# A change to a kernel

A Trainium2 kernel in raw Bass. Each change is traced through the code before it is run; then its result is given, and at the end why.

## The inputs

From the reference program:

~~~python
kernel_name = 'mk_early_fusion_d2_tok_img768_r4_f1f5f2'
~~~

The reference program's inputs, by name, type and shape:

~~~text
x: float32 [16, 3, 96, 96]
txt: float32 [16, 512, 192]
L0_tok_ln_w: float32 [3, 96, 96]
L0_tok_ln_b: float32 [3, 96, 96]
L0_tok_conv_w: float32 [3, 3, 1, 1]
L0_tok_conv_b: float32 [3]
L0_tok_proj_w: float32 [192, 768]
L0_tok_proj_b: float32 [192]
L0_tok_pos_emb: float32 [1, 36, 192]
L0_attn_W_qkv: float32 [192, 576]
L0_attn_W_proj: float32 [192, 192]
L0_attn_b_proj: float32 [192]
L0_attn_proj_mat: float32 [44, 16]
L0_ffn_Wqk: float32 [192, 384]
L0_ffn_bqk: float32 [384]
L0_ffn_Wv: float32 [3, 192, 64]
L0_ffn_bv: float32 [3, 64]
L0_ffn_conv_w: float32 [64, 1, 3]
L0_ffn_conv_b: float32 [64]
L0_ffn_glob: float32 [4, 64]
L0_ffn_pos_bias: float32 [64, 64]
L0_ffn_Wg1: float32 [192, 32]
L0_ffn_bg1: float32 [32]
L0_ffn_Wg2: float32 [32, 3]
L0_ffn_bg2: float32 [3]
L0_ffn_Wp: float32 [192, 192]
L0_ffn_bp: float32 [192]
L1_attn_wq: float32 [192, 192]
L1_attn_bq: float32 [192]
L1_attn_wk: float32 [192, 192]
L1_attn_bk: float32 [192]
L1_attn_wv: float32 [192, 192]
L1_attn_bv: float32 [192]
L1_attn_wo: float32 [192, 192]
L1_attn_bo: float32 [192]
L1_attn_th1_w: float32 [12, 12]
L1_attn_th1_b: float32 [12]
L1_attn_th2_w: float32 [12, 12]
L1_attn_th2_b: float32 [12]
L1_ffn_Ws: float32 [192, 9]
L1_ffn_bs: float32 [9]
L1_ffn_W1: float32 [9, 192, 768]
L1_ffn_b1: float32 [9, 768]
L1_ffn_W2: float32 [9, 768, 192]
L1_ffn_b2: float32 [9, 192]
~~~

## The kernel

This version passes the check below. Parts that the changes do not touch are left out, as marked.

~~~python
from contextlib import ExitStack
import concourse.bass as bass
from concourse import mybir
from concourse.alu_op_type import AluOpType as ALU
ACT = mybir.ActivationFunctionType
AX = mybir.AxisListType
F32, I32, U32 = mybir.dt.float32, mybir.dt.int32, mybir.dt.uint32
B = 16
IMG, PATCH, CH = 96, 16, 3
SIDE = IMG // PATCH
NPATCH = SIDE * SIDE
PIX = CH * PATCH * PATCH
NTXT = 512
N = NPATCH + NTXT
R = 110
T = 5
NP = R * T
LAST = N - R * (T - 1)
D = 192
C = 96
KC = D // C
H = 12
HD = D // H
# ... lines 24 to 32 left out
SLOT_TILES = (B * N + E1 * (SL - 1)) // SL
NEG = -1.0e30
QT = 10
QG = 9
NG = 5
GQ = QT * QG
NTILE = NP // QT
QL = NTILE - NG * QG
QH = QT // 2
HQ = H * QH
MR = 64 + HQ + 1
SB = 3
PC = 64
NC = D // PC
HG = H // 4
QB = (4, 6, 0)
KB = 2
# ... lines 50 to 55 stand in the diff
    def __init__(self, nc, name, per, primed=False):
        self.sem, self.per, self.first = nc.alloc_semaphore(name), per, int(primed)
    def prime(self, eng):
        eng.sem_inc(self.sem, self.per)
    def now(self, turn, k):
        return turn * self.per + (self.first * self.per + k)
    def before(self, turn, k):
        assert self.first and k >= 1
        return turn * self.per + k
class Count:
    def __init__(self, nc, name, first=0):
        self.sem, self.first = nc.alloc_semaphore(name), first
    def prime(self, eng):
        eng.sem_inc(self.sem, self.first)
    def at(self, base, k):
# ... lines 71 to 88 left out
def setup(k, A):
# ... lines 90 to 92 left out
    k.ident = nc.alloc_sbuf_tensor("ident", [128, 128], F32)
# ... lines 94 to 96 left out
    k.PS = nc.alloc_psum_tensor("PS", [128, 8, 512], F32)
def early_weights(k, pf_ctx, ga_ctx):
    nc = k.nc
    def sb(ctx, name, shape):
        return ctx.enter_context(nc.sbuf_tensor("w_" + name, shape, F32, side="right"))
# ... lines 102 to 104 left out
    ga.wv = sb(ga_ctx, "ga_wv", [C + 1, KC, D])
    ga.wg1 = sb(ga_ctx, "ga_wg1", [C + 1, KC, HID])
    ga.wg2 = sb(ga_ctx, "ga_wg2", [PC + HID, 2 * E0])
# ... lines 108 to 114 left out
    pf.own34 = sb(pf_ctx, "pf_own34", [2 * M, 2 * (HD + 1)])
    pf.epsrow = sb(pf_ctx, "pf_epsrow", [2 * M + 1, 2 * M])
    pf.eps = sb(pf_ctx, "pf_eps", [128, 1])
def late_weights(k, ctx):
    nc = k.nc
    def sb(name, shape):
        return ctx.enter_context(nc.sbuf_tensor("w_" + name, shape, F32))
    k.th = Core()
    th = k.th
    th.wq = sb("th_wq", [C + 1, KC, NC, PC])
    th.wk = sb("th_wk", [C + 1, KC, D])
    th.wv = sb("th_wv", [C + 1, KC, D])
# ... lines 127 to 129 left out
    th.b1 = sb("th_b1", [MR, 1])
    th.one = sb("th_one", [128, 2])
    th.mix = sb("th_mix", [MR, H, QH])
def text(k, eng, A, images, landed):
# ... lines 134 to 137 left out
    for t in range(1, T):
        n0 = t * R - NPATCH
        eng.dma_start(k.X[0:rows(t), b0 * T + t:b1 * T:T, :], txt[n0:n0 + rows(t)]).then_inc(landed, 16)
def patch_tokens(k, A):
    nc, X, PS = k.nc, k.X, k.PS
    KP = PIX // 128
# ... lines 144 to 146 left out
    with ExitStack() as ctx:
        def sb(name, shape):
            return ctx.enter_context(nc.sbuf_tensor("tk_" + name, shape, F32))
        feat = sb("feat", [C, HM])
        wqk = sb("wqk", [C, KC, 2 * D])
        wT = sb("wT", [C, 2, KC, NC, 2 * PC])
        own = sb("own", [2 * M, 2])
        projT = sb("projT", [128, KP, D])
        weff = sb("weff", [128, KP, D])
        cw = sb("cw", [128, CH * CH])
        cb = sb("cb", [128, CH])
        cbw = sb("cbw", [128, KP, W3])
# ... lines 159 to 165 left out
        xT = sb("xT", [128, 2, KP, W3])
# ... lines 167 to 174 left out
        def sem(name):
            return nc.alloc_semaphore("tk_" + name)
# ... lines 177 to 185 left out
        HC, PAIRS, HV = H // KC, H // 2, HD + 1
        PW = 2 * M + 1
        pieces = A["L0_attn_W_qkv"].rearrange("(c p) n -> p c n", p=PC)
        pf = k.pf
        with nc.Block() as block:
            def take_turned(act, g):
# ... lines 192 to 195 left out
                act.activation(xT[:, g % 2].rearrange("p (a q) n -> p a (q n)", a=2), PS[:, bank:bank + 2, 0:KP // 2 * W3], ACT.Copy) \
# ... lines 197 to 201 left out
            def product(pe, g):
# ... lines 203 to 205 left out
                for q in range(KP):
                    ins = pe.matmul(PS[0:W3, 4 + g % 2, 0:D], xT[:, g % 2, q, :], weff[:, q, :], start=q == 0, stop=q == KP - 1)
                ins.then_inc(prod, 1)
            @block.sync
            def _(sp):
                sp.dma_start(wqk[:], chunked(A["L0_attn_W_qkv"])[:, :, 0:2 * D]).then_inc(wqk_in, 16)
                sp.wait_ge(ez, 1)
                for h in range(HC):
                    sp.dma_start(feat[h * HD:(h + 1) * HD, h * M:(h + 1) * M], A["attn_proj_matT"]).then_inc(feat_in, 16)
# ... lines 215 to 219 left out
                for j in range(G3):
                    s = slice(j * NPATCH, (j + 1) * NPATCH)
                    sp.dma_start(posb[s], A["L0_tok_pos_emb"][0]).then_inc(w_in, 16)
                for j in range(G3):
                    s = slice(j * NPATCH, (j + 1) * NPATCH)
                    sp.dma_start(lnw[s], A["tok_ln_w_patches"]).then_inc(ln_in, 16)
                    sp.dma_start(lnb[s], A["tok_ln_b_patches"]).then_inc(ln_in, 16)
                for a in range(2):
                    sp.dma_start(pf.wK[a * PC:(a + 1) * PC, :, HM:HM + D], pieces[:, :, (1 + a) * D:(2 + a) * D]).then_inc(pf_in, 16)
                    sp.dma_start(pf.wQ[a * PC:(a + 1) * PC, :, HM:HM + C], pieces[:, :, a * C:(a + 1) * C]).then_inc(pf_in, 16)
# ... lines 230 to 237 left out
            def _(act):
# ... lines 239 to 249 left out
                for q in range(2):
                    w, sign = ((pf.wQ, 0.5), (pf.wK, -0.5))[q]
                    for a in range(2):
                        act.wait_ge(folded, 2 * q + a + 1)
                        s = slice(a * PC, (a + 1) * PC)
                        act.activation(w[s, :, 0:HM], PS[s, 3 * a:3 * a + 3, 0:HM], ACT.Copy, scale=sign).then_inc(folded_in, 1)
# ... lines 256 to 265 left out
            def _(pool):
# ... lines 267 to 269 left out
                pool.memset(k.ident[:], 0.0).then_inc(filled, 1)
# ... lines 271 to 400 left out
class Norm:
# ... lines 402 to 404 left out
        def sb(n, shape):
            return ctx.enter_context(nc.sbuf_tensor(name + n, shape, F32))
# ... lines 407 to 411 left out
        self.xT = sb("xT", [C + 1, KC, NP])
# ... lines 413 to 439 left out
    def pe(self, pe, b):
        PS, ident = self.k.PS, self.k.ident
        for t in range(T):
            pe.wait_ge(self.xn_ready.sem, self.xn_ready.now(b, t + 1))
            for c in range(KC):
                bank, at = (c, t * R) if t < T - 1 else (2, c * R)
# ... lines 446 to 448 left out
    def act(self, act, b):
        PS, W = self.k.PS, (T - 1) * R
        for c in range(KC):
            act.wait_ge(self.turned.sem, self.turned.now(b, c + 1))
            act.activation(self.xT[0:C, c, 0:W], PS[0:C, c, 0:W], ACT.Copy).then_inc(self.xT_ready.sem, 1)
# ... lines 454 to 456 left out
def kin(c):
    return C + 1 if c == KC - 1 else C
def performer(k, A):
    nc, X, PS, ident = k.nc, k.X, k.PS, k.ident
    EPS, HC, PAIRS = 1e-4, H // KC, H // 2
    HALF = 0.125 ** 0.5
    NT = B * T
# ... lines 464 to 471 left out
    with ExitStack() as ctx:
        def sb(name, shape):
            return ctx.enter_context(nc.sbuf_tensor("pf_" + name, shape, F32))
# ... lines 475 to 479 left out
        xT = sb("xT", [128, 3, NC, NP])
# ... lines 481 to 503 left out
        def sem(name):
            return nc.alloc_semaphore("pf_" + name)
# ... lines 506 to 516 left out
        filled, ready, gm, gsub, gexp = (sem(n) for n in ("filled", "ready", "gm", "gsub", "gexp"))
# ... lines 518 to 532 left out
        with nc.Block() as block:
            @block.sync
            def _(sp):
# ... lines 536 to 551 left out
                for e in range(E0):
                    sp.dma_start(ga.wv[0:C, :, e * HD0:(e + 1) * HD0], chunked(A["L0_ffn_Wv"][e])).then_inc(ga_in, 16)
                    sp.dma_start(ga.wv[C:C + 1, KC - 1, e * HD0:(e + 1) * HD0], row(A["L0_ffn_bv"][e])).then_inc(ga_in, 16)
                sp.dma_start(ga.wg1[0:C], chunked(A["L0_ffn_Wg1"])).then_inc(ga_in, 16)
                sp.dma_start(ga.wg1[C:C + 1, KC - 1, :], row(A["L0_ffn_bg1"])).then_inc(ga_in, 16)
                for i in range(2):
                    e = slice(i * E0, (i + 1) * E0)
                    sp.dma_start(ga.wg2[i * PC:i * PC + HID, e], A["L0_ffn_Wg2"]).then_inc(ga_in, 16)
# ... lines 560 to 565 left out
                for b in range(B):
# ... lines 567 to 569 left out
                    sp.dma_start(spill[b], xT[0:PC, b % 3].rearrange("p c n -> p (c n)")).then_inc(spilled[b % 3], 16)
# ... lines 571 to 779 left out
            def _(act):
                def take(u):
                    if u < NT:
# ... lines 783 to 787 left out
                        act.activation(xT[:, slot(u), :, cols(u)], PS[:, XB + u % 2, 0:NC * R].rearrange("p (c n) -> p c n", c=NC),
                                       ACT.Copy).then_inc(xT_in, 1)
                def keys(u):
# ... lines 791 to 800 left out
                    act.activation(sq[:, u % 4, :], PS[0:R, p, HM:HM + D], ACT.Square, scale=HALF).then_inc(ksq, 1)
# ... lines 802 to 809 left out
                for s in range(KSTEPS):
                    u0, u1 = 2 * s, 2 * s + 1
                    for b in images_at(s, LAG - 2):
                        act.wait_ge(warg, b + 1)
                        act.activation(w[:, b], w[:, b], ACT.Exp, scale=-1.0).then_inc(wexp, 1)
# ... lines 815 to 829 left out
                act.activation(scale[:], scale[:], ACT.Exp).then_inc(gexp, 1)
                def square(u):
# ... lines 832 to 835 left out
                    act.activation(sq[:, u % 4, :].rearrange("p (a n) -> p a n", a=2), PS[0:R, p:p + 2, HM:HM + C], ACT.Square,
                                   scale=HALF).then_inc(qsq, 1)
                def raise_queries(u):
                    act.wait_ge(qsub, u + 1)
                    act.activation(f[:, u % 4, :], f[:, u % 4, :], ACT.Exp).then_inc(qexp, 1)
# ... lines 841 to 970 left out
def gated_attention(k, A):
    nc, X, PS, ident = k.nc, k.X, k.PS, k.ident
    SCALE = HD0 ** -0.5
    HALF = NP // 2
# ... lines 975 to 980 left out
    with ExitStack() as ctx:
        def sb(name, shape):
            return ctx.enter_context(nc.sbuf_tensor("ga_" + name, shape, F32))
        wqk, wv, wg1, wg2, wpa, wpb, cw, cb = (k.ga.wqk, k.ga.wv, k.ga.wg1, k.ga.wg2, k.ga.wpa, k.ga.wpb, k.ga.cw, k.ga.cb)
# ... lines 985 to 988 left out
        blank, drawn, mixed, th_in = (nc.alloc_semaphore("ga_" + n) for n in ("blank", "drawn", "mixed", "th_in"))
# ... lines 990 to 995 left out
        xT = sb("xT", [C + 1, 2, KC, NP])
# ... lines 997 to 1015 left out
        P = sb("P", [R, 4, 2, NP])
# ... lines 1017 to 1019 left out
        def sem(name):
            return nc.alloc_semaphore("ga_" + name)
        ready = sem("ready")
# ... lines 1023 to 1043 left out
        def scores(n, u):
            t = place(n)[1]
            at = 512 * bank_of(n, u)
# ... lines 1047 to 1065 left out
        count = 0
# ... lines 1067 to 1090 left out
        with nc.Block() as block:
            @block.sync
            def _(sp):
                for c in range(NC):
                    sp.dma_start(th.wq[0:C, :, c, :], chunked(A["attn1_wqT"])[:, :, c * PC:(c + 1) * PC]).then_inc(th_in, 16)
                    sp.dma_start(th.wq[C:C + 1, KC - 1, c, :], row(A["L1_attn_bq"])[:, c * PC:(c + 1) * PC]).then_inc(th_in, 16)
# ... lines 1097 to 1107 left out
                for h in range(H):
                    for s in range(2):
                        p = s * 64 + h * QH
                        sp.dma_start(th2[p:p + QH, :], A["attn1_th2_wT"][h:h + 1].broadcast_to([QH, H])).then_inc(th_in, 16)
                        sp.dma_start(th.b1[p:p + QH, :], row(A["L1_attn_th1_b"])[:, h:h + 1].broadcast_to([QH, 1])).then_inc(th_in, 16)
                for h in range(H - 4, H):
                    sp.dma_start(th.wo[h % 4 * 32:h % 4 * 32 + HD, 1, :], A["attn1_woT"][h * HD:(h + 1) * HD, :]).then_inc(th_in, 16)
                sp.dma_start(th.wo[:, 0, :], A["attn1_woT"][0:128, :]).then_inc(th_in, 16)
                for s in range(2):
                    sp.dma_start(th2[s * 64 + HQ:s * 64 + HQ + 1, :], row(A["L1_attn_th2_b"])).then_inc(th_in, 16)
                sp.dma_start(th.wo[HD:HD + 1, 1, :], row(A["L1_attn_bo"])).then_inc(th_in, 16)
                sp.wait_ge(th_in, NTH)
            @block.gpsimd
            def _(pool):
# ... lines 1122 to 1126 left out
                def convolve(p, i, part):
# ... lines 1128 to 1131 left out
                    if part == 0:
# ... lines 1133 to 1139 left out
                        pool.tensor_scalar(side[:, 0], src[:, 0:N], cw[:, 0:1], None, ALU.mult).then_inc(convd, 1)
# ... lines 1141 to 1147 left out
                pool.memset(xT[C:C + 1], 1.0).then_inc(ready, 1)
                pool.wait_ge(ready, 1)
                power(0)
                pool.wait_ge(powed, 1)
                pool.memset(q01[:, :, :, 0:1], 0.0).then_inc(ready, 1)
                pool.wait_ge(ready, 2)
                pool.memset(q01[:, :, :, N + 1:NP + 2], 0.0).then_inc(ready, 1)
                pool.wait_ge(ready, 3)
                pool.memset(qc[:, :, :, N:NP], 0.0).then_inc(ready, 1)
                pool.wait_ge(ready, 4)
                pool.memset(q2[:, :, N:NP], 0.0).then_inc(ready, 1)
                pool.wait_ge(ready, 5)
                pool.wait_ge(xn_in, 2 * T)
                pool.memset(g1[HID:PC], 0.0).then_inc(ready, 1)
                pool.wait_ge(ready, 6)
                pool.memset(g1[HID:HID + 1], 1.0).then_inc(ready, 1)
                pool.wait_ge(ready, 7)
                pool.memset(c2[HD0:HD0 + 1], 1.0).then_inc(ready, 1)
                pool.wait_ge(ready, 8)
# ... lines 1167 to 1172 left out
                pool.affine_select(out=d3[:, 0:H, :], in_=d3[:, 0:H, :], compare_op=ALU.not_equal, fill=1.0, base=0,
                                   pattern=[[-QH, H], [-1, QH]], channel_multiplier=1).then_inc(drawn, 1)
# ... lines 1175 to 1177 left out
                pool.affine_select(out=d3[:, 0:H, :], in_=d3[:, 0:H, :], compare_op=ALU.not_equal, fill=1.0, base=-64,
                                   pattern=[[-QH, H], [-1, QH]], channel_multiplier=1).then_inc(drawn, 1)
                pool.wait_ge(drawn, 5)
                for s in range(2):
                    pool.affine_select(out=d3[:, H, :], in_=d3[:, H, :], compare_op=ALU.not_equal, fill=float(N),
                                       base=-(64 * s + HQ), pattern=[[0, QH]], channel_multiplier=1).then_inc(drawn, 1)
# ... lines 1184 to 1200 left out
            def _(dve):
# ... lines 1202 to 1224 left out
                def take(n, piece):
# ... lines 1226 to 1229 left out
                    if kind == "E":
# ... lines 1231 to 1236 left out
                        dve.tensor_copy(k2[half, p % 2, j * HALF:j * HALF + nn], PS[HD0:128, bank, 0:nn]).then_inc(taken[m % 2], 1)
# ... lines 1238 to 1249 left out
                def gates_first(p):
# ... lines 1251 to 1253 left out
                    def done(ins, at):
                        ins.then_inc(gate, 1)
                        dve.wait_ge(gate, base + at)
# ... lines 1257 to 1265 left out
                def gates_last(p):
# ... lines 1267 to 1269 left out
                    def done(ins, at):
                        ins.then_inc(gate, 1)
                        dve.wait_ge(gate, base + at)
# ... lines 1273 to 1353 left out
            def _(act):
                def take(n, piece):
# ... lines 1356 to 1364 left out
                    if kind == "X":
                        tiles = 2 if j < 2 else 1
                        at = 2 * j * R
# ... lines 1368 to 1388 left out
                for n in range(FIRST, END):
                    s, p = n % STEP, n // STEP
                    ps = pieces(n)
                    if s == 9 and p + 1 < PAIRS:
                        wait_taken(act, (p + 1, ("L", 0, 0)))
                        act.activation(ge[:], gd[:], ACT.Exp).then_inc(gexp, 1)
                    for u in range(2):
                        m = n - TURN
                        if 0 <= m < NS:
# ... lines 1398 to 1402 left out
                            act.activation(PT[:, m % 2, u, 0:tiles, :], PS[0:R, TB, 0:tiles * R].rearrange("p (t n) -> p t n", n=R),
                                           ACT.Copy).then_inc(turned_in, 1)
                        if 0 <= n < NS:
# ... lines 1406 to 1409 left out
                            act.activation(P[:, n % 4, u, 0:keys(t)], scores(n, u), ACT.Exp, bias=nmx[:, n % 4, u:u + 1],
# ... lines 1411 to 1415 left out
                    if s == 10 and p + 1 < PAIRS:
                        act.wait_ge(gate, 15 * (p + 1) + 8)
                        act.activation(ge[:], gd[:], ACT.Exp).then_inc(gexp, 1)
                    if late(n):
# ... lines 1420 to 1422 left out
                        act.activation(PT[0:LAST, m % 2, :, T - 1, :], PS[0:LAST, MISC[i % 2], 0:2 * R]
                                       .rearrange("p (u n) -> p u n", u=2), ACT.Copy).then_inc(taken[i % 2], 1)
            @block.tensor
            def _(pe):
# ... lines 1427 to 1430 left out
                def give(n, piece):
# ... lines 1432 to 1435 left out
                    at = slice(j * HALF, (j + 1) * HALF)
                    tiles = range(2 * j, min(2 * j + 2, T))
                    def half(wc, rows_out):
                        for c in range(KC):
                            ins = pe.matmul(PS[0:rows_out, bank, 0:HALF], wc(c), xT[0:kin(c), i, c, at], start=c == 0, stop=c == KC - 1)
                        return ins
                    if kind == "X":
                        for t in tiles:
                            q = 2 * T * p + T * i + t
                            pe.wait_ge(xn_in, q + 1)
                            for c in range(KC):
                                x0 = ((t - 2 * j) * KC + c) * R
                                ins = pe.transpose(PS[0:C, bank, x0:x0 + R], xn[:, q % 4, c * C:(c + 1) * C], ident[0:R, 0:R])
                    else:
# ... lines 1450 to 1452 left out
                        pe.wait_ge(ready, 1)
                        if kind == "H":
                            for c in range(KC):
                                for q in range(4):
                                    ins = pe.matmul(PS[q * HID:(q + 1) * HID, bank, 0:HALF], wg1[0:kin(c), c, :],
                                                    xT[0:kin(c), q // 2, c, q % 2 * HALF:(q % 2 + 1) * HALF], start=c == 0, stop=c == KC - 1)
                        elif kind == "Q":
                            ins = half(lambda c: wqk[0:kin(c), c, 0:128], 128)
                        elif kind == "K":
                            ins = half(lambda c: wqk[0:kin(c), c, 128:256], 128)
                        elif kind == "E":
                            ins = half(lambda c: wqk[0:kin(c), c, 256:384], 128)
                        elif kind == "L":
                            pe.wait_ge(ready, 7)
# ... lines 1467 to 1470 left out
                        else:
                            for t in tiles:
                                for c in range(KC):
                                    ins = pe.matmul(PS[0:R, bank, (t - 2 * j) * D:(t - 2 * j + 1) * D], xT[0:kin(c), i, c, t * R:(t + 1) * R],
                                                    wv[0:kin(c), c, :], start=c == 0, stop=c == KC - 1)
                    ins.then_inc(given[m % 2], 1)
                def turn(m, u):
# ... lines 1478 to 1481 left out
                    for kt in range(min(t + 1, 4)):
                        ins = pe.transpose(PS[0:R, TB, kt * R:(kt + 1) * R], P[:, m % 4, u, kt * R:(kt + 1) * R], ident[0:R, 0:R])
                    ins.then_inc(turned, 1)
                def turn_late(m, i):
                    bank = begin(i)
                    for u in range(2):
                        ins = pe.transpose(PS[0:LAST, bank, u * R:(u + 1) * R], P[:, m % 4, u, (T - 1) * R:N], ident[0:R, 0:R])
                    ins.then_inc(given[i % 2], 1)
                def produce(m, i):
# ... lines 1491 to 1493 left out
                    pe.wait_ge(ready, 8)
# ... lines 1495 to 1498 left out
                def score_pair(n):
                    p, t, kind = place(n)
                    s, d, nk = p % 2, t * R, keys(t)
                    if n == 0:
                        pe.wait_ge(ready, 5)
# ... lines 1504 to 1519 left out
                    lo, hi = slice(0, HD0), slice(HD0, 128)
# ... lines 1521 to 1526 left out
                    for a, b in ((0, min(nk, 512)), (512, nk)):
                        if a < b:
                            for u in range(2):
                                at = 512 * bank_of(n, u)
                                ins = pe.matmul(flat[0:R, at + a:at + b], qs[u], ks[u][:, a:b], start=True, stop=True)
# ... lines 1532 to 1551 left out
                def stream(count):
                    for _ in range(count):
                        pe.matmul(PS[:, VB, 0:2 * D], ident[0:C, :], wqk[0:C, 0, :], start=True, stop=True)
                stream(6)
                for n in range(FIRST, END):
                    ps = pieces(n)
                    for u in range(2):
                        if 0 <= n - TURN < NS:
                            turn(n - TURN, u)
                        if n == TURN:
                            stream(1 + u)
                        if FIRST <= n < FIRST + 3 and u == 1:
                            stream(1)
# ... lines 1565 to 1572 left out
                    if spare(n):
                        i = number[n, "spare"]
                        bank = begin(i)
                        pe.matmul(PS[:, bank, 0:D], ident[0:C, :], wqk[0:C, 0, 0:D], start=True, stop=True).then_inc(given[i % 2], 1)
                        pe.matmul(PS[:, bank, D:2 * D], ident[0:C, :], wqk[0:C, 0, D:2 * D], start=True, stop=True).then_inc(taken[i % 2], 1)
                    if 0 <= n + 1 < NS:
                        score_pair(n + 1)
                    if n in (0, 1):
                        stream(1)
                    if 0 <= n - GIVE < NS:
# ... lines 1583 to 1589 stand in the diff
    SLOTS = {3: (("Y03", -1),), 8: (("Y4", -1), ("Xb", 1)), 13: (("Xa", 1),), 17: (("Ra", -1),), 22: (("Rb", -1),),
             26: (("Q0", 1),), 31: (("Q1", 1),), 35: (("Q2", 1),), 40: (("K01", 1), ("La", -1)),
             44: (("K2", 1), ("Lb", -1), ("V4", 1)), 54: (("V03", 1),)}
    wq, wk, wv, wo, ws, th1, b1, one, mix = (k.th.wq, k.th.wk, k.th.wv, k.th.wo, k.th.ws, k.th.th1, k.th.b1, k.th.one, k.th.mix)
    with ExitStack() as ctx:
        def sb(name, shape):
            return ctx.enter_context(nc.sbuf_tensor("th_" + name, shape, F32))
        st = sb("st", [R, 2, T, 6])
        mv = sb("mv", [R, 2, T, 2])
# ... lines 1599 to 1620 stand in the diff
        largest, bias, recip, scaled = sem("largest"), sem("bias"), sem("recip"), sem("scaled")
        qg_in, score, prob, mixed, p2_in, pv, summed = (sem(n) for n in
                                                        ("qg_in", "score", "prob", "mixed", "p2_in", "pv", "summed"))
        spread = sem("spread")
        done = {x: sem(x + "_done") for x in "YXRQKVL"}
        taken = {x: sem(x + "_taken") for x in "YXRQKVL"}
        saved, kept, expert_in, cleared, fetched = (sem(n) for n in ("saved", "kept", "expert_in", "cleared", "fetched"))
        saved_last = sem("saved_last")
        SAVE = 16 * 2 * T
        PER = {"Y": 2, "X": 2, "R": 2, "Q": 3, "K": 2, "V": 2, "L": 2}
        ORDER = {"Y03": 1, "Y4": 2, "Xb": 1, "Xa": 2, "Ra": 1, "Rb": 2, "Q0": 1, "Q1": 2, "Q2": 3, "K01": 1, "K2": 2,
                 "V4": 1, "V03": 2, "La": 1, "Lb": 2}
        def count(part, im):
# ... lines 1634 to 1638 left out
        for b, i, n in STEPS:
            if 0 <= n + SB < NT:
                tile_at[n + SB] = len(uses)
                uses.append([("T", n + SB)])
# ... lines 1643 to 1650 left out
        def wait_bank(eng, u):
            for part, m in uses[u - SB] if u >= SB else ():
# ... lines 1653 to 1656 left out
                else:
                    eng.wait_ge(taken[part[0]], count(part, m))
                    if part[0] == "Q":
                        eng.wait_ge(spread, count(part, m))
        def save(eng, im, a, landed):
            rows_of = tokens[im * N:(im + 1) * N].rearrange("n (c a d) -> n c a d", c=NC, a=2)
# ... lines 1663 to 1665 left out
        with nc.Block() as block:
            @block.sync
            def _(sp):
                for a in range(2):
                    sp.dma_start(wz[a * PC:(a + 1) * PC], A["L1_ffn_W1"][0].rearrange("(c p) n -> p c n", c=NC)).then_inc(expert_in, 16)
                for f in range(FC):
                    sp.dma_start(bz[:, f:f + 1], A["L1_ffn_b1"][0, f * 128:(f + 1) * 128].rearrange("(p a) -> p a", a=1)).then_inc(expert_in, 16)
                sp.wait_ge(ready, 5)
                for n0, n in ((0, R), (R, SL - R)):
                    sp.dma_start(tokens[B * N + n0:B * N + n0 + n], v[0:n, 1].rearrange("p t h d -> p (t h d)")[:, 0:2 * D]).then_inc(cleared, 16)
                for im in range(B):
# ... lines 1677 to 1679 left out
                    sp.wait_ge(taken["R"], count("Rb", im))
                    if im == 2:
                        sp.wait_ge(kept, 16 * 2)
                        for a in range(2):
                            for b in range(2):
                                xt = turned[b].rearrange("(c p) n -> p c n", p=PC)
                                sp.dma_start(xz[a * PC:(a + 1) * PC, b], xt[:, :, a * HALF:(a + 1) * HALF]).then_inc(fetched, 16)
                    sp.dma_start(turned[im].rearrange("(c p) n -> p c n", c=KC), rT[0:C]).then_inc(kept, 16)
                sp.wait_ge(saved, SAVE * B - 16 * T)
                sp.wait_ge(expert_in, 16 * (2 + FC))
                sp.wait_ge(fetched, 16 * 4)
# ... lines 1691 to 1702 stand in the diff
                    m = n + SB + 1
                    if is_tile(m):
                        im, at = m // NTILE, m % NTILE * QT
                        if at == 0:
                            pool.wait_ge(taken["Q"], count("Q2", im))
                            pool.wait_ge(spread, count("Q2", im))
                        if m >= SB:
                            pool.wait_ge(score, m - SB + 1)
                        for s in range(2):
                            ins = pool.tensor_tensor(qg[:, m % SB, :, 64 * s:64 * s + HQ].rearrange("p c (h n) -> p c h n", n=QH),
                                                     qT[:, im % 2, :, at + s * QH:at + (s + 1) * QH].unsqueeze(2)
                                                     .broadcast_to([128, NC, H, QH]),
                                                     th1[:].unsqueeze(3).broadcast_to([128, NC, H, QH]), ALU.mult)
# ... lines 1716 to 1726 left out
            def _(dve):
# ... lines 1728 to 1744 left out
                def next_norm(im, i):
                    if i <= T:
                        stat_of(im, 0, i)
                    if i == 6:
                        dve.wait_ge(powed, im + 1)
                        if im:
                            dve.wait_ge(done["X"], count("Xa", im - 1))
                        if im >= 3:
                            dve.wait_ge(done["R"], count("Rb", im - 3))
# ... lines 1754 to 1758 left out
                def last_norm(im, i):
                    if 9 <= i <= 9 + T:
                        if i == 9:
                            dve.wait_ge(taken["Y"], count("Y4", im))
                        stat_of(im, 1, i - 9)
                    if i == 15:
                        dve.wait_ge(rpowed, im + 1)
                        if im + 2 < B:
                            dve.wait_ge(done["X"], count("Xa", im + 2))
                        else:
                            dve.wait_ge(done["R"], count("Rb", im - 1))
# ... lines 1770 to 1777 left out
                def take(part, im, u):
                    bank = 2 * (u % SB)
                    dve.wait_ge(done[part[0]], count(part, im))
# ... lines 1781 to 1786 left out
                    elif part[0] == "Q":
                        if im >= 2:
                            dve.wait_ge(qg_in, (im - 1) * NTILE)
                        for s in range(2):
                            ins = dve.tensor_copy(qT[s * PC:(s + 1) * PC, im % 2, int(part[1]), 0:HALF], PS[0:PC, bank, 0:HALF])
                    elif part[0] == "K":
                        if im >= 2:
                            dve.wait_ge(score, (im - 1) * NTILE)
                        if im >= 2:
                            dve.wait_ge(done["L"], count("La" if part == "K01" else "Lb", im - 2))
                        if part == "K01":
                            ins = dve.tensor_copy(kT[:, im % 2, 0:2], PS[:, bank:bank + 2, 0:HK])
                        else:
                            ins = dve.tensor_copy(kT[:, im % 2, 2], PS[:, bank, 0:HK])
                    else:
                        t0, t1 = (0, 3) if part == "La" else (3, T)
# ... lines 1803 to 1808 stand in the diff
                        m = n + 2
                        p, bank = m % SB, 2 * (tile_at[m] % SB)
                        dve.wait_ge(score, m + 1)
                        dve.tensor_reduce(nmx[:, p:p + 1], PS[0:MR, bank:bank + 2, 0:HK], AX.XY, ALU.max, negate=True) \
                           .then_inc(largest, 1)
                        dve.wait_ge(largest, m + 1)
                        dve.tensor_scalar(nb[:, p:p + 1], nmx[:, p:p + 1], b1[:, 0:1], b1[:, 0:1], ALU.subtract, ALU.add) \
                           .then_inc(bias, 1)
                    if before:
                        for part, im in items(*before):
                            if part[0] in "YQKL":
                                take(part, im, item_at[before])
                    if is_tile(n + 1):
                        m = n + 1
                        p = m % SB
# ... lines 1824 to 1826 left out
                        if m >= SB:
                            dve.wait_ge(mixed, m - SB + 1)
                        dve.tensor_scalar(mixn[:, p], mix[:], rs[:, p:p + 1], None, ALU.mult).then_inc(scaled, 1)
                    if before and is_tile(n - 1) and before[1] in ENDS:
                        bb, g = before[0], ENDS.index(before[1])
                        nq = GQ if g < NG else QL * QT
                        dve.wait_ge(pv, bb * GROUPS + g + 1)
                        if bb:
                            dve.wait_ge(done["Y"], count("Y4", bb - 1))
                        bank = 2 * (values_at[before] % SB)
                        dve.tensor_tensor(oT[:, :, g * GQ:g * GQ + nq], PS[:, bank, 0:2 * nq].rearrange("p (g n) -> p g n", g=2),
                                          one[:].unsqueeze(2).broadcast_to([128, 2, nq]), ALU.add).then_inc(summed, 1)
# ... lines 1839 to 1844 left out
            def _(act):
                def spread_queries(part, im, u):
                    act.wait_ge(done["Q"], count(part, im))
                    if im >= 2:
                        act.wait_ge(qg_in, (im - 1) * NTILE)
                    for s in range(2):
                        ins = act.activation(qT[s * PC:(s + 1) * PC, im % 2, int(part[1]), HALF:NP],
                                             PS[PC:2 * PC, 2 * (u % SB) + 1, 0:HALF], ACT.Copy)
                    ins.then_inc(spread, 1)
                def take(part, im, u):
                    bank = 2 * (u % SB)
                    act.wait_ge(done[part[0]], count(part, im))
                    if part[0] == "V":
                        if im == 0:
                            act.wait_ge(ready, 5)
                        if im == 1:
                            act.wait_ge(cleared, 32)
                        if im >= 2:
# ... lines 1863 to 1871 stand in the diff
                        to = xT if part[0] == "X" else rT
                        if part == "Xb" and im:
                            act.wait_ge(done["V"], count("V03", im - 1))
                        if part == "Ra" and im:
                            act.wait_ge(done["L"], count("Lb", im - 1))
                            act.wait_ge(kept, 16 * im)
                        if part[1] == "a":
                            ins = act.activation(to[0:C, :, 0:W], PS[0:C, bank:bank + 2, 0:W], ACT.Copy)
                        else:
                            ins = act.activation(to[0:C, :, W:NP], PS[0:C, bank + 1, 0:KC * R].rearrange("p (c n) -> p c n", c=KC),
                                                 ACT.Copy)
                    ins.then_inc(taken[part[0]], 1)
                for b, i, n in STEPS:
                    if is_tile(n):
                        g = min(n % NTILE // QG, NG)
                        at = n % NTILE - g * QG
                        act.wait_ge(mixed, n + 1)
# ... lines 1889 to 1895 stand in the diff
                    for m in filter(is_tile, ahead):
                        p, bank = m % SB, 2 * (tile_at[m] % SB)
# ... lines 1898 to 1904 stand in the diff
                            take(part, im, item_at[b, i])
                        if part[0] == "Q":
                            spread_queries(part, im, item_at[b, i])
            @block.tensor
            def _(pe):
                def turn(bank, part, im):
                    if part[0] == "X":
                        pe.wait_ge(xn_in, T * im + (1 if part == "Xb" else T))
                    elif part == "Ra":
                        pe.wait_ge(ra_in, im + 1)
                    else:
                        pe.wait_ge(rn_in, im + 1)
                    for t in range(T - 1) if part[1] == "a" else (T - 1,):
                        for c in range(KC):
                            o, at = (bank + c, t * R) if t < T - 1 else (bank + 1, c * R)
                            ins = pe.transpose(PS[0:C, o, at:at + R], xn[:, t, c * C:(c + 1) * C], ident[0:R, 0:R])
                    return ins
                def product(part, im, u):
                    bank = 2 * (u % SB)
                    if part[0] in "XR":
                        ins = turn(bank, part, im)
                    elif part[0] == "Y":
                        pe.wait_ge(summed, (im + 1) * GROUPS)
                        for t in range(4) if part == "Y03" else (4,):
                            to = PS[0:R, bank + t // 2 % 2, t % 2 * D:(t % 2 + 1) * D]
                            for c in range(2):
                                ins = pe.matmul(to, oT[:, c, t * R:(t + 1) * R], wo[:, c, :], start=c == 0, stop=c == 1)
                    elif part[0] == "Q":
                        c = int(part[1])
                        pe.wait_ge(taken["X"], count("Xa", im))
                        for ci in range(KC):
                            for a in range(2):
                                ins = pe.matmul(PS[a * PC:(a + 1) * PC, bank + a, 0:HALF], wq[0:kin(ci), ci, c],
                                                xT[0:kin(ci), ci, a * HALF:(a + 1) * HALF], start=ci == 0, stop=ci == KC - 1)
                    elif part[0] == "K":
                        for c in ((0, 1) if part == "K01" else (2,)):
                            for ci in range(KC):
                                for a in range(2):
# ... lines 1943 to 1953 stand in the diff
                        for t in range(3) if part == "La" else range(3, T):
                            for c in range(KC):
# ... lines 1956 to 1966 stand in the diff
                        p = n % SB
# ... lines 1968 to 1978 stand in the diff
                        p, bank, im = m % SB, 2 * (tile_at[m] % SB), m // NTILE
                        pe.wait_ge(qg_in, m + 1)
                        if m % NTILE == 0:
                            pe.wait_ge(taken["K"], count("K2", im))
                        wait_bank(pe, tile_at[m])
# ... lines 1984 to 1991 stand in the diff
                        for part, im in items(b, i):
                            if b == B and part in TAIL:
                                pe.wait_ge(p2_in, NT)
                                stream(TAIL[part])
                            product(part, im, item_at[b, i])
                    if is_tile(n) and i in ENDS:
                        g = ENDS.index(i)
                        nq = GQ if g < NG else QL * QT
                        pe.wait_ge(p2_in, n + 1)
                        if g == 0:
                            pe.wait_ge(taken["V"], count("V03", b))
                        wait_bank(pe, values_at[b, i])
                        bank = 2 * (values_at[b, i] % SB)
                        for hg in range(HG):
                            for t in range(T):
                                for j in range(4):
                                    if hg < 2:
                                        h, at, c = 2 * j + hg, (2 * j + hg) * 32 - hg * HD, 0
# ... lines 2010 to 2016 stand in the diff
def experts(k, A, out, late):
    nc, X, PS, ident = k.nc, k.X, k.PS, k.ident
    NT, HT, HALF = B * T, B * T // 2, NP // 2
    JT = -(-B * N // SL)
    tokens = nc.dram_tensor("ex_tokens", (B * N + SL, 2 * D), F32, kind="Internal").ap()
    result = out.rearrange("b n d -> (b n) d")
    turned = nc.dram_tensor("ex_turned", (B, D, NP), F32, kind="Internal").ap()
    with ExitStack() as ctx:
        def sb(name, shape, dt=F32, side="left"):
            return ctx.enter_context(nc.sbuf_tensor("ex_" + name, shape, dt, side=side))
# ... lines 2027 to 2029 left out
        x = sb("x", [128, 2, NC, HALF], side="right")
# ... lines 2031 to 2043 left out
        cx = sb("cx", [SL, AHEAD, NC, 2 * PC])
# ... lines 2045 to 2049 left out
        def sem(name):
            return nc.alloc_semaphore("ex_" + name)
        with ExitStack() as first:
            def tmp(name, shape, dt=F32):
                return first.enter_context(nc.sbuf_tensor("ez_" + name, shape, dt))
            h = tmp("h", [128, FC, NP])
# ... lines 2056 to 2067 left out
            count = tmp("count", [R, E1])
# ... lines 2069 to 2098 left out
            with nc.Block() as block:
                @block.sync
                def _(sp):
                    def fetch(b):
                        xt = turned[b].rearrange("(c p) n -> p c n", p=PC)
                        for a in range(2):
                            sp.dma_start(x[a * PC:(a + 1) * PC, b % 2], xt[:, :, a * HALF:(a + 1) * HALF]).then_inc(x_in[b % 2], 16)
# ... lines 2106 to 2109 left out
                    for b in range(B):
# ... lines 2111 to 2114 left out
                        at = result[b * N:(b + 1) * N]
                        sp.dma_start(at[0:N - LAST].rearrange("(t r) d -> r t d", r=R), X[:, b * T:b * T + T - 1, :]).then_inc(kept, 16)
                        sp.dma_start(at[N - LAST:N], X[0:LAST, b * T + T - 1, :]).then_inc(kept, 16)
# ... lines 2118 to 2132 left out
                def _(act):
                    act.wait_ge(routed, 2)
                    act.activation(e[:], e[:], ACT.Exp).then_inc(exped, 1)
                    for b in range(B):
                        for f in range(FC):
# ... lines 2138 to 2141 left out
                            act.activation(h[:, f, :].rearrange("p (a n) -> p a n", a=2), PS[:, bank:bank + 2, 0:HALF],
# ... lines 2143 to 2148 left out
                        for i in firsts:
                            for a in range(2):
                                act.dma_start(w1[a * PC:(a + 1) * PC, i].rearrange("p c f n -> p c (f n)"),
# ... lines 2152 to 2155 left out
                    for j in range(NS):
# ... lines 2157 to 2159 left out
                        act.activation(cxT[:, j % 2].rearrange("p c n -> p (c n)"), PS[:, j % 2, 0:NC * SL], ACT.Copy).then_inc(xcopied, 1)
# ... lines 2161 to 2164 left out
                def _(pool):
# ... lines 2166 to 2180 left out
                    pool.iota(ident_of[:].rearrange("p (b t) -> p b t", t=T), pattern=[[N, B], [R, T]], base=1, channel_multiplier=1,
# ... lines 2182 to 2363 left out
                def _(pe):
                    for b in range(B):
# ... lines 2366 to 2411 left out
                        if b == FLIP:
# ... lines 2413 to 2417 left out
                            pe.transpose(PS[:, 4, 256:256 + E1 * FC], b1_rows[:], ident[0:E1 * FC, 0:E1 * FC]).then_inc(flipped, 1)
# ... lines 2419 to 2510 left out
~~~

## The check

Each version is built for the chip and then run in the instruction-level simulator with its race detector on. The run must end, and the outputs must be finite and agree with the reference within bounds. A version can fail by a data race, a semaphore race, a deadlock, NaN or inf, wrong values, a read of memory that it has not written, or a refusal by the build. The simulator fills memory that was never written with NaN and refuses most reads of bytes that still belong to an earlier tile. The race detector takes semaphore waits and drains, with what follows from them, as order. Queue order serves between TensorE's matmuls and transposes, except in the row-tile case below; on another engine it does not order a compute instruction's write after an earlier compute instruction's read, whatever the distance. It also counts as data races, when nothing orders them, two engines on one PSUM bank and 32-partition quadrant, reads included; two matmuls from different row tiles of one tiling mode into one bank and quadrant; and two Pool instructions in which different Q7 cores both read or both write the same 16 partitions, the cores being counted from each operand's start partition. A wait on an engine's compute instruction covers its earlier compute instructions. Most reads of SBUF or PSUM bytes last written under another tensor's name are refused, padding included.

## Change 1, to the kernel above

~~~diff
--- before.py
+++ after.py
@@ -50,6 +50,10 @@
 VPB = 5
 MB = 6
 VO = T * HQ
+HK = N // 2
+KP = NP // 2 // T
+PK = 64 + KP
+XW = NP + 8
 def rows(t):
     return LAST if t == T - 1 else R
 class Signal:
@@ -1583,7 +1587,7 @@
                         values(n - GIVE)
 def talking_heads(k, A, logits, tokens, turned, wz, bz, xz):
     nc, X, PS, ident = k.nc, k.X, k.PS, k.ident
-    HALF, HK = NP // 2, N // 2
+    HALF = NP // 2
     NT = B * NTILE
     GROUPS = NG + 1
     ENDS = [(g + 1) * QG - 1 for g in range(NG)] + [NTILE - 1]
@@ -1599,22 +1603,22 @@
         ve = sb("ve", [R, 2, T])
         rstd = sb("rstd", [R, 2, T])
         xn = sb("xn", [R, T, D])
-        xT = sb("xT", [C + 1, KC, NP])
+        xT = sb("xT", [C + 1, KC, XW])
         rT = sb("rT", [C + 1, KC, NP])
         qT = sb("qT", [128, 2, NC, NP])
         kT = sb("kT", [128, 2, NC, HK])
-        v = sb("v", [R, 2, T, H, 32])
+        v = sb("v", [128, 2, T, H, 32])
         qg = sb("qg", [128, SB, NC, 2 * 64])
         nmx = sb("nmx", [MR, SB])
         nb = sb("nb", [MR, SB])
         rs = sb("rs", [MR, SB])
         mixn = sb("mixn", [MR, SB, H, QH])
-        P = sb("P", [MR, SB, NP])
-        P2 = sb("P2", [R, T, H, QL * QT])
+        P = sb("P", [MR, SB, 2, HK + 1])
+        P2 = sb("P2", [PK, T, H, QL * QT])
         oT = sb("oT", [128, 2, NP])
         def sem(name):
             return nc.alloc_semaphore("th_" + name)
-        ready = sem("ready")
+        ready, gapped = sem("ready"), sem("gapped")
         var, powed, xn_in = sem("var"), sem("powed"), sem("xn_in")
         rvar, rpowed, ra_in, rn_in = sem("rvar"), sem("rpowed"), sem("ra_in"), sem("rn_in")
         stat = sem("stat")
@@ -1691,12 +1695,12 @@
                 sp.wait_ge(kept, 16 * B)
             @block.gpsimd
             def _(pool):
-                pool.memset(xT[C:C + 1], 1.0).then_inc(ready, 1)
+                pool.memset(xT[C:C + 1, :, 0:NP], 1.0).then_inc(ready, 1)
                 pool.wait_ge(ready, 1)
                 pool.wait_ge(var, 1)
                 pool.tensor_tensor(rstd[:, 0], ve[:, 0], k.mhalf[0:R, 0:T], ALU.pow).then_inc(powed, 1)
                 pool.wait_ge(powed, 1)
-                for i, (a, x) in enumerate(((rT[C:C + 1], 1.0), (qg[:], 0.0), (P[:], 0.0), (v[:], 0.0))):
+                for i, (a, x) in enumerate(((rT[C:C + 1], 1.0), (qg[:], 0.0), (P[:], 0.0), (v[:], 0.0), (xT[:, :, NP:XW], 0.0))):
                     pool.memset(a, x).then_inc(ready, 1)
                     pool.wait_ge(ready, i + 2)
                 for b, i, n in STEPS:
@@ -1803,6 +1807,8 @@
                         ins = dve.tensor_copy(logits[:, im * T + t0:im * T + t1, :],
                                               PS[0:R, bank, HK + t0 * E1:HK + t1 * E1].rearrange("p (t e) -> p t e", e=E1))
                     ins.then_inc(taken[part[0]], 1)
+                for q in (32, 96):
+                    dve.memset(PS[q:q + 32, MB:MB + 2, 0:VO], 0.0).then_inc(gapped, 1)
                 before = None
                 for b, i, n in STEPS:
                     if is_tile(n + 2):
@@ -1863,9 +1869,9 @@
                             act.wait_ge(pv, (im - 1) * GROUPS)
                         if part == "V03":
                             ins = act.activation(v[:, im % 2, 0:4, :, 0:HD].rearrange("p (a t) h d -> p a (t h) d", a=2),
-                                                 PS[0:R, bank:bank + 2, 0:2 * D].rearrange("p a (t d) -> p a t d", d=HD), ACT.Copy)
+                                                 PS[:, bank:bank + 2, 0:2 * D].rearrange("p a (t d) -> p a t d", d=HD), ACT.Copy)
                         else:
-                            ins = act.activation(v[:, im % 2, 4, :, 0:HD], PS[0:R, bank + 1, 0:D].rearrange("p (h d) -> p h d", d=HD),
+                            ins = act.activation(v[:, im % 2, 4, :, 0:HD], PS[:, bank + 1, 0:D].rearrange("p (h d) -> p h d", d=HD),
                                                  ACT.Copy)
                     else:
                         W = (T - 1) * R
@@ -1889,7 +1895,7 @@
                         if at == 0 and n:
                             act.wait_ge(pv, n // NTILE * GROUPS + g)
                         act.activation(P2[:, :, :, at * QT:(at + 1) * QT].rearrange("p t h (s n) -> p s (t h) n", s=2),
-                                       PS[0:R, MB:MB + 2, 0:VO].rearrange("p s (x n) -> p s x n", n=QH), ACT.Copy).then_inc(p2_in, 1)
+                                       PS[0:PK, MB:MB + 2, 0:VO].rearrange("p s (x n) -> p s x n", n=QH), ACT.Copy).then_inc(p2_in, 1)
                     ahead = [n + 3] if i in ENDS and n >= 0 else []
                     if not (n >= 1 and (i - 1) % NTILE in ENDS):
                         ahead = [n + 2] + ahead
@@ -1898,7 +1904,7 @@
                         act.wait_ge(bias, m + 1)
                         if m >= SB:
                             act.wait_ge(mixed, m - SB + 1)
-                        act.activation(P[:, p, 0:N].rearrange("p (a n) -> p a n", a=2), PS[0:MR, bank:bank + 2, 0:HK], ACT.Exp,
+                        act.activation(P[:, p, :, 0:HK], PS[0:MR, bank:bank + 2, 0:HK], ACT.Exp,
                                        bias=nb[:, p:p + 1], accum_out=rs[:, p:p + 1]).then_inc(prob, 1)
                     for part, im in items(b, i):
                         if part[0] in "XRV":
@@ -1943,11 +1949,15 @@
                                     ins = pe.matmul(PS[a * PC:(a + 1) * PC, bank + c % 2, 0:HK], wk[0:kin(ci), ci, c * PC:(c + 1) * PC],
                                                     xT[0:kin(ci), ci, a * HK:(a + 1) * HK], start=ci == 0, stop=ci == KC - 1)
                     elif part[0] == "V":
+                        if im == 0:
+                            pe.wait_ge(ready, 6)
                         for t in range(4) if part == "V03" else (4,):
-                            to = PS[0:R, bank + t // 2 if t < 4 else bank + 1, t % 2 * D:(t % 2 + 1) * D]
+                            o, at = bank + t // 2 if t < 4 else bank + 1, t % 2 * D
                             for c in range(KC):
-                                ins = pe.matmul(to, xT[0:kin(c), c, t * R:(t + 1) * R], wv[0:kin(c), c, :],
-                                                start=c == 0, stop=c == KC - 1)
+                                for a in range(2):
+                                    n0 = a * HK + t * KP
+                                    ins = pe.matmul(PS[a * PC:(a + 1) * PC, o, at:at + D], xT[0:kin(c), c, n0:n0 + PC], wv[0:kin(c), c, :],
+                                                    start=c == 0, stop=c == KC - 1)
                     else:
                         pe.wait_ge(taken["R"], count("Rb", im))
                         pe.wait_ge(ready, 2)
@@ -1956,11 +1966,11 @@
                                 ins = pe.matmul(PS[0:R, bank, HK + t * E1:HK + (t + 1) * E1], rT[0:kin(c), c, t * R:(t + 1) * R],
                                                 ws[0:kin(c), c, :], start=c == 0, stop=c == KC - 1)
                     ins.then_inc(done[part[0]], 1)
-                def stream(count):
+                def stream(count, bank=MB):
                     for _ in range(count):
-                        pe.matmul(PS[:, MB, 0:2 * D], ident[0:C, :], wk[0:C].rearrange("p c n -> p (c n)"), start=True, stop=True)
+                        pe.matmul(PS[:, bank, 0:2 * D], ident[0:C, :], wk[0:C].rearrange("p c n -> p (c n)"), start=True, stop=True)
                 TAIL = {"Y03": 4, "Ra": 7, "La": 1}
-                stream(5)
+                stream(5, 2 * SB - 1)
                 pe.wait_ge(ready, 1)
                 for b, i, n in STEPS:
                     if is_tile(n):
@@ -1968,11 +1978,14 @@
                         pe.wait_ge(scaled, n + 1)
                         if n:
                             pe.wait_ge(p2_in, n)
+                        else:
+                            pe.wait_ge(gapped, 2)
                         for t in range(T):
-                            for s in range(2):
-                                a = slice(64 * s, 64 * s + HQ + 1)
-                                ins = pe.matmul(PS[0:R, MB + s, t * HQ:(t + 1) * HQ], P[a, p, t * R:(t + 1) * R], mixn[a, p],
-                                                start=True, stop=True)
+                            for a in range(2):
+                                for s in range(2):
+                                    q = slice(64 * s, 64 * s + HQ + 1)
+                                    ins = pe.matmul(PS[64 * a:64 * a + KP, MB + s, t * HQ:(t + 1) * HQ], P[q, p, a, t * KP:(t + 1) * KP],
+                                                    mixn[q, p], start=True, stop=True)
                         ins.then_inc(mixed, 1)
                     if is_tile(n + SB):
                         m = n + SB
@@ -1984,8 +1997,9 @@
                         for c in range(NC):
                             for a in range(2):
                                 s = slice(a * PC, (a + 1) * PC)
-                                ins = pe.matmul(PS[0:MR, bank + a, 0:HK], qg[s, p, c, 0:MR], kT[s, im % 2, c, :],
-                                                start=c == 0, stop=c == NC - 1)
+                                for o, w in ((0, 64), (64, MR)):
+                                    ins = pe.matmul(PS[o:w, bank + a, 0:HK], qg[s, p, c, o:w], kT[s, im % 2, c, :],
+                                                    start=c == 0, stop=c == NC - 1)
                         ins.then_inc(score, 1)
                     if (b, i) in item_at:
                         wait_bank(pe, item_at[b, i])
@@ -2010,7 +2024,7 @@
                                     else:
                                         h, at, c = 8 + j, (8 + j) * 32, 1
                                     ins = pe.matmul(PS[32 * j:32 * j + 32, bank, c * nq:(c + 1) * nq],
-                                                    v[:, b % 2, t].rearrange("p h d -> p (h d)")[:, at:at + 32], P2[:, t, h, 0:nq],
+                                                    v[0:PK, b % 2, t].rearrange("p h d -> p (h d)")[:, at:at + 32], P2[:, t, h, 0:nq],
                                                     start=t == 0 and hg != 1, stop=t == T - 1 and hg != 0)
                         ins.then_inc(pv, 1)
                 stream(6)
~~~

### Trace

1. The diff in order.
 - Globals HK=548//2=274, KP=550//2//5=55, PK=119, XW=558; the local HK goes.
 - xT [97,2,558], v on 128 partitions, P [125,3,2,275], P2 on 119 partitions, new semaphore gapped.
 - Pool: the ones memset of xT is limited to 0:NP, and a fifth loop memset zeroes xT[:, :, 550:558].
 - DVE: two PSUM memsets, partitions 32-63 and 96-127, banks 6-7, columns 0:300, each incrementing gapped.
 - ACT: V copies take 128 partitions, the P2 copy takes 119, Exp writes P[:, p, :, 0:274].
 - PE: V in two 64-row halves with a ready 6 wait; opening stream into bank 5; gapped wait; mix split by key half; score split into output rows 0-63 and 64-124; values with v[0:PK].

2. Names and space. `patch_tokens` sets its own KP locally, so it is untouched. P stays 3·2·275=1650 floats per partition, equal to 3·550. v and P2 change only partition counts, which the allocator reserves over all 128 anyway. xT grows by 2·8·4=64 bytes. The total cannot be formed, and the growth is small.

3. Key order. Does each P2 row meet its own V row? Mix writes PS[64a:64a+55] from P[q, p, a, t*55:(t+1)*55], so row 64a+j of block t is key 274a+55t+j, since Exp puts score bank a (kT half a, from xT[a*HK...]) into P[..., a, :]. V puts xT columns n0=a*274+t*55 onward at rows 64a+j: the same token. First trip t=0, a=0: keys 0-54. Middle t=2, a=1: 384-438. Last t=4, a=1: 494-548. For a=0, t=4, j=54 the P column is 274, which Exp never writes and `(P[:], 0.0)` zeroed on every row, the bias row 60 included. So key 274 is counted once, from half 1, and token 548 gets weight zero. The mapping is exact.

4. Bounds of V: the largest n0 is 274+220=494, and 494+64=558=XW. Columns 550-557 come from the new memset over all 97 partitions; columns 548-549 are written by the Xb copy `to[0:C, :, W:NP]` with its ones row set to NP. All are written under xT.

5. Does V of image 0 run before the padding is zero? Pool: first memset gives ready 1; loop i=0..4 gives 2,3,4,5,6. PE has `pe.wait_ge(ready, 6)` for im 0. The older waits of 5 still name v, which is i=3. Pool waits after every memset, so neither Q7 cores nor order are in doubt. Pool depends there on `var` from DVE, not on V, so no cycle is added.

6. xT reuse. V4 now reads columns 220-283 and 494-557, and V03 reads up to 274+165+63=502, so both read across the Xa/Xb split. Writes before: V4 sits at slot 44 and V03 at 54, after Q0's `pe.wait_ge(taken["X"], count("Xa", im))`, count 2 of the pair, hence after Xb as well. Overwrite after: ACT waits done["V"] at V03 of im-1 before Xb at slot 8, with Xa later on ACT under that same observed wait. V4 precedes V03 on PE, whose matmuls the Trainium skill's TensorE page says complete in order. Both directions hold.

7. Rows 55-63 of P2. ACT reads PS[0:119], but mix writes only 0-54 and 64-118. The DVE memset covers 32-63. The skill's PSUM page says inactive partitions of a written quadrant keep their data. Could the opening stream overwrite the zeros or collide? It now targets 2*SB-1=5, away from 6-7. PE waits gapped 2 before tile 0; the two increments are both DVE's. Then mixed leads to ACT's read. The other streams into MB are TAIL, after `pe.wait_ge(p2_in, NT)`, and the final one, after the last P2 copy. The zeros therefore survive all tiles. A 4-byte DVE memset into PSUM is legal.

8. Does the bank 5 stream clash? No other engine touches bank 5 until a done, score or similar increment from a later PE instruction. PE against PE has queue order, and its full-array mode differs from the 64-row mode.

9. Row tiles. Mix with s=0 reads partitions 0-60 into bank 6; s=1 reads 64-124 into bank 7. Score half a reads partitions 64a onward into bank+a, with bank even. So in 64-row mode each bank has one row tile: even banks 0, odd banks 64. V uses 96 or 97 contraction rows and values 119, both a single row tile. No two row tiles of one tiling mode share a bank.

10. Accumulation flags. Score: for each c, a, the outputs 0-63 and 64-124 are in different quadrants; start at c==0 clears only the quadrants written. V: a=0 and a=1 groups interleave over c but occupy quadrants 0-1 and 2-3; the t=1 group starts after t=0 finished both c, and clearing bits keeps data. Mix matmuls are single. All sums are kept.

11. Shapes. Exp: [125,2,274] both sides. P2 copy: output [119,2,60,5], input 300=60·5. V03: [128,2,24,16] on both. V4: bank+1, at=0 as written; ACT reads bank+1. V in every bank writes 128 partitions, all those read. Values: v[0:119] with P2 of 119 partitions. Score rows 60-63 come from zeroed qg columns, so DVE's 125-row reduce reads finite data.

12. Values of v. Rows 55-63 hold real, finite products against zero P2 rows, contributing 0. Columns HD:32 are zero on 128 partitions by `(v[:], 0.0)`. Rows 119-127 are excluded by v[0:PK]. The sync DMA from v[0:n, 1] still reads the zeros, guarded by ready 5, and ACT waits cleared 32 for im 1.

13. WAR on P: Exp waits mixed m-SB+1, which is on the last mix matmul of that tile. The zero column is never rewritten. Exp's first trip follows bias, largest and score, and score follows qg_in, issued after all Pool memsets.

14. No fault was found. The riskiest access is ACT's read of PSUM rows 55-63 in banks 6-7, closed by `pe.wait_ge(gapped, 2)` together with `stream(5, 2 * SB - 1)`; next is V's read of xT columns 550-557, closed by the wait on ready 6. The forecast is a pass, with residual risk in unseen lines.

Verdict before the run: it passes the check (chance of passing: 90 in 100).

### Result

The version passed the check. It also gave the right result on a Trainium2 chip.

## Why change 1 passed

A near version failed with a data race:

~~~text
RaceCondition: Serialization hazard (Pool instruction with Q7 core 0 writing SBUF partitions 96-111 then Pool instruction with Q7 core 6 writing SBUF partitions 96-111): the earlier instruction is Pool instruction #839 and engine Pool is only synchronized with Pool instructions through #838 when the current instruction issues; two Q7 cores both reading, or both writing, the same 16 SBUF partitions at the same time can corrupt data and hang the Pool engine (seen on trn2 hardware). Make the Pool engine wait for the earlier instruction's completion before it issues the current one.
Earlier instruction:
[cut]
~~~

From that version to this one:

~~~diff
--- before.py
+++ after.py
@@ -1696,11 +1696,10 @@
             @block.gpsimd
             def _(pool):
-                pool.memset(xT[C:C + 1, :, 0:NP], 1.0)
-                pool.memset(xT[:, :, NP:XW], 0.0).then_inc(ready, 1)
+                pool.memset(xT[C:C + 1, :, 0:NP], 1.0).then_inc(ready, 1)
                 pool.wait_ge(ready, 1)
                 pool.wait_ge(var, 1)
                 pool.tensor_tensor(rstd[:, 0], ve[:, 0], k.mhalf[0:R, 0:T], ALU.pow).then_inc(powed, 1)
                 pool.wait_ge(powed, 1)
-                for i, (a, x) in enumerate(((rT[C:C + 1], 1.0), (qg[:], 0.0), (P[:], 0.0), (v[:], 0.0))):
+                for i, (a, x) in enumerate(((rT[C:C + 1], 1.0), (qg[:], 0.0), (P[:], 0.0), (v[:], 0.0), (xT[:, :, NP:XW], 0.0))):
                     pool.memset(a, x).then_inc(ready, 1)
                     pool.wait_ge(ready, i + 2)
@@ -1951,4 +1950,6 @@
                                                     xT[0:kin(ci), ci, a * HK:(a + 1) * HK], start=ci == 0, stop=ci == KC - 1)
                     elif part[0] == "V":
+                        if im == 0:
+                            pe.wait_ge(ready, 6)
                         for t in range(4) if part == "V03" else (4,):
                             o, at = bank + t // 2 if t < 4 else bank + 1, t % 2 * D
~~~

The change adds a Pool memset that starts at partition 0, `xT[:, :, NP:XW]`, beside one that starts at partition 96, `xT[C:C + 1, :, 0:NP]`. By the message, the Q7 cores are counted from each operand's start partition. The ones row at partition 96 is therefore written by core 0. The 97-partition padding memset reaches partition 96 through core 6. The columns are disjoint, but both cores write in partitions 96-111.

The near version issued these two memsets back to back, with only the second incrementing `ready`. The message names exactly core 0 then core 6 on partitions 96-111, with Pool synchronized only through #838 when #839 was the earlier instruction.

Here the ones memset has its own increment, followed by `pool.wait_ge(ready, 1)`. The padding memset is the fifth loop entry, reached after `pool.wait_ge(ready, i + 2)` has waited for the v memset (`ready` 5). The rT memset, which also starts at 96, was waited for at `ready` 2.

Moving the padding out of `ready` 1 means PE's early wait no longer covers columns 550-557. The added `pe.wait_ge(ready, 6)` for image 0 covers them before V reads up to column 557. A version without that wait was not run.

The trace in hindsight. Step 5 decided it: it counted `ready` 1 to 6, noted that Pool waits after every memset so that "neither Q7 cores nor order are in doubt", and tied V's first read to `pe.wait_ge(ready, 6)`. It did not name the pair, partition 96 from core 0 and from core 6, that the near version's message reports.



Steps 6 and 8 lean partly on left-out lines that build the step and item tables: the order of Q, V and X items, and the first users of bank 5. The passing run settles both for the simulator. It also settles the doubts over the zeroed rows 55-63, the row tiles and the key mapping; the chip run gave the right result as well.

To carry over. When a Pool memset over many partitions from start 0 is added next to one starting at partition 96 of the same tile, count the Q7 cores from each start and look for a Pool wait between them, even where the columns are disjoint. If the memset moves to a later semaphore value, check that its first reader waits for that value.
